# A change to a kernel

A Trainium2 kernel in raw Bass. Each change is traced through the code before it is run; then its result is given, and at the end why.

## The inputs

The reference program's inputs, by name, type and shape:

~~~text
x: float32 [8, 256, 256]
ctx_1024: float32 [8, 256, 256]
mask_BxS2_if1: int32 [8, 256]
mask_Bx1xS2_ik0: int32 [8, 1, 256]
g_xattn: float32 [4]
g_ffn: float32 [4]
L0_xattn_Wq: float32 [256, 256]
L0_xattn_Wk: float32 [256, 256]
L0_xattn_Wv: float32 [256, 256]
L0_xattn_Wcq: float32 [256, 256]
L0_xattn_Wck: float32 [256, 256]
L0_xattn_Wcv: float32 [256, 256]
L0_xattn_gamma: float32 [256]
L0_xattn_beta: float32 [256]
L0_xattn_W1: float32 [256, 256]
L0_xattn_b1: float32 [256]
L0_ffn_router_W: float32 [256, 15]
L0_ffn_router_b: float32 [15]
L0_ffn_sW1: float32 [256, 256]
L0_ffn_sb1: float32 [256]
L0_ffn_sW2: float32 [256, 256]
L0_ffn_sb2: float32 [256]
L0_ffn_eW1: float32 [15, 256, 256]
L0_ffn_eb1: float32 [15, 256]
L0_ffn_eW2: float32 [15, 256, 256]
L0_ffn_eb2: float32 [15, 256]
L1_xattn_Wq: float32 [256, 256]
L1_xattn_bq: float32 [256]
L1_xattn_Wk: float32 [256, 256]
L1_xattn_bk: float32 [256]
L1_xattn_Wv: float32 [256, 256]
L1_xattn_bv: float32 [256]
L1_xattn_Wo: float32 [256, 256]
L1_xattn_bo: float32 [256]
L1_ffn_gate_w: float32 [8, 256]
L1_ffn_expert_gate: float32 [8, 704, 256]
L1_ffn_expert_up: float32 [8, 704, 256]
L1_ffn_expert_down: float32 [8, 256, 704]
L1_ffn_shared_gate: float32 [704, 256]
L1_ffn_shared_up: float32 [704, 256]
L1_ffn_shared_down: float32 [256, 704]
L2_xattn_Wq: float32 [256, 256]
L2_xattn_bq: float32 [256]
L2_xattn_Wk: float32 [256, 256]
L2_xattn_bk: float32 [256]
L2_xattn_Wv: float32 [256, 256]
L2_xattn_bv: float32 [256]
L2_xattn_Wo: float32 [256, 256]
L2_xattn_bo: float32 [256]
L2_ffn_ln_gamma: float32 [256]
L2_ffn_ln_beta: float32 [256]
L2_ffn_Wr: float32 [8, 256]
L2_ffn_W12: float32 [8, 2048, 256]
L2_ffn_W3: float32 [8, 256, 1024]
L3_xattn_ln_gamma: float32 [256]
L3_xattn_ln_beta: float32 [256]
L3_xattn_w_q: float32 [256, 1024]
L3_xattn_w_kv: float32 [256, 2048]
L3_xattn_w_out: float32 [1024, 256]
L3_xattn_b_out: float32 [256]
L3_xattn_gate: float32 [1]
L3_ffn_shared_up: float32 [1, 256, 1024]
L3_ffn_shared_down: float32 [1, 1024, 256]
L3_ffn_routed_up: float32 [8, 256, 1024]
L3_ffn_routed_down: float32 [8, 1024, 256]
L3_ffn_router_w: float32 [256, 8]
~~~

## The kernel

This version passes the check below. Parts that the changes do not touch are left out, as marked.

~~~python
from contextlib import ExitStack
import numpy as np
import concourse.bass as bass
from concourse import mybir
from concourse.alu_op_type import AluOpType as ALU
F32 = mybir.dt.float32
F32R = mybir.dt.float32r
BF16 = mybir.dt.bfloat16
I32 = mybir.dt.int32
ACT = mybir.ActivationFunctionType
AX = mybir.AxisListType
P = 128
B = 8
S = 256
D = 256
N = B * S
T = N // P
KC = D // P
TB = S // P
BS = 128
XROWS = 64 * BS
BIG = 3.0e38
# ... lines 23 to 58 left out
        v.tensor_scalar(dst[:, t, :], src[:, t, :], st["mv"][:, t, 0:1], st["rstd"][:, t:t + 1],
                        ALU.subtract, ALU.mult)
# ... lines 61 to 65 left out
class Alloc:
# ... lines 67 to 77 left out
    def sem(self, name):
        self.sems.append(self.nc.alloc_semaphore(f"{self.name}_{name}"))
        return self.sems[-1]
def result_rows(E, K):
    return (N * K + E * (BS - 1)) // BS * BS
def moe_phase(nc, G, name, layer, E, K, FC, CG, R, NS, NRAW, EARLY, PER, glu, func, shared, w_dram, rw_dram, rb_dram=None,
# ... lines 84 to 97 left out
    UW = (2 if glu else 1) * HC
    CW = KC * UW + CG * D
# ... lines 100 to 105 left out
    NGA = 4 if LATE and glu else 8
# ... lines 107 to 118 left out
    x, ident = G["x"], G["ident"]
    tg = G["tanh_g"][:, 4 + layer:5 + layer]
    with ExitStack() as ctx:
        M = Alloc(nc, ctx, name)
        sb, ps, sem = M.sb, M.ps, M.sem
# ... lines 124 to 127 left out
        p_k, slot_r = G["p_k"], G["slot_r"]
# ... lines 129 to 139 left out
        bn, mv = (early("bn", [P, T, 6]), early("mv", [P, T, 2])) if layer == 0 else (None, G["mv"])
# ... lines 141 to 143 left out
        nT = [early(f"nT{q}", [P, KC, P]) for q in range(2)]
# ... lines 145 to 176 left out
        if LATE:
            gath = [sb(f"gath{q}", [P, K, D]) for q in range(NGA)]
        else:
            gath = [whi[:, :, :].rearrange("p r c -> p (r c)")[:, K * D * q:K * D * (q + 1)].bitcast(F32).rearrange("p (k d) -> p k d", k=K)
# ... lines 181 to 187 left out
        loaded, var_ready, rstd_ready, stats, n_ready, nt_turned, nT_ready, lg_ready = (sem(s) for s in (
# ... lines 189 to 221 left out
        def up_cols(g, k):
            at = g * CW + k * UW
            return slice(at, at + UW)
        def down_cols(g, c):
            at = g * CW + KC * UW + c * D
# ... lines 227 to 232 left out
        with nc.Block() as block:
# ... lines 234 to 280 left out
            def _(pool):
                def split_piece(u):
                    src, hi_, lo_ = pieces[u]
                    cols = raw[u % NRAW][:, 0:src.shape[1]]
# ... lines 285 to 314 left out
                if LATE:
                    at, q = loads[-1]
# ... lines 317 to 567 left out
            def _(v):
                def bc_e(a):
                    return a[:, :].rearrange("p (t o) -> p t o", o=1).broadcast_to([P, T, E])
                def moments(g):
                    if layer == 0:
                        for t in range(8 * g, 8 * g + 8):
                            v.bn_stats(bn[:, t, :], x[:, t, :])
                        v.drain()
                        for t in range(8 * g, 8 * g + 8):
                            v.bn_aggr(mv[:, t, :], bn[:, t, :])
                        v.drain()
                    r8 = slice(8 * g, 8 * g + 8)
                    v.tensor_scalar(tmp[:, r8], mv[:, r8, 1], 1e-5, None, ALU.add).then_inc(var_ready, 1)
# ... lines 581 to 929 left out
def setup_phase(nc, G, I):
    with ExitStack() as ctx:
        A = Alloc(nc, ctx, "set")
        loaded = A.sem("loaded")
        before = A.sb("before", [P, P])
# ... lines 935 to 956 left out
    G = {
        "x": A.sb("x", [P, T, D]),
        "ident": A.sb("ident", [P, P]),
        "identr": A.sb("identr", [P, P], F32R),
        "before_bf": A.sb("before_bf", [P, P], BF16),
        "ones_bf": A.sb("ones_bf", [P, P], BF16),
# ... lines 963 to 967 left out
        "p_k": [A.sb(f"p_{k}", [P, T]) for k in range(3)],
        "slot_r": A.sb("slot_r", [P, T, 3], I32),
        "tanh_g": A.sb("tanh_g", [P, 8]),
        "mv": A.sb("mv", [P, T, 2]),
# ... lines 972 to 977 left out
def moe_layer(nc, G, I, layer, jobs=(), out=None):
# ... lines 979 to 1033 left out
def load_split(nc, name, jobs, st_cols, loads=None, vector_first=None, scalar_first=None, pool_work=None):
    with ExitStack() as ctx:
        A = Alloc(nc, ctx, name)
# ... lines 1037 to 1080 left out
def wide_phase(nc, G, I, name, layer, K, rows, weights, w, inner, gate):
# ... lines 1082 to 1095 left out
    with ExitStack() as ctx:
        A = Alloc(nc, ctx, name)
        sb, ps, sem = A.sb, A.ps, A.sem
        hl = lambda n, shape: [sb(f"{n}_{h}", shape, F32R) for h in ("hi", "lo")]
        x, ident = G["x"], G["ident"]
        wq, wk, wv, wo = (w[n] for n in ("q", "k", "v", "o"))
        seen = sb("seen", [P, TB])
        tg, bo, gb, gate_sb = sb("tg", [P, 1]), sb("bo", [P, D]), sb("gb", [P, 2, D]), sb("gate", [P, 1])
        bn, mv = sb("bn", [P, T, 6]), sb("mv", [P, T, 2])
        root, root2, var, minus_half = (sb(n, [P, T]) for n in ("root", "root2", "var", "minus_half"))
        gath = sb("gath", [P, TB, K, D])
        QT, KT = hl("QT", [P, H, S]), hl("KT", [P, 8, S])
        V = hl("V", [P, TB, HD])
        n_sb = sb("n", [P, TB, D])
        nT, cT = hl("nT", [P, KC, S]), hl("cT", [P, KC, S])
# ... lines 1111 to 1118 left out
        loaded, tg_ready, cleared, c_in = (sem(n) for n in ("loaded", "tg_ready", "cleared", "c_in"))
        rows_in, rows_used, mv_ready, root_ready, biased, bo_ready = (
            sem(n) for n in ("rows_in", "rows_used", "mv_ready", "root_ready", "biased", "bo_ready"))
        s_ready, m_ready, e_done, r_done, n_done, t_ready, ph_done, pl_done, pv_done, oh_done, ol_done, out_ready = (
            sem(n) for n in ("s_ready", "m_ready", "e_done", "r_done", "n_done", "t_ready", "ph_done", "pl_done", "pv_done",
                             "oh_done", "ol_done", "out_ready"))
        n_ready, rd_ready, rd_hi, rd_done = (sem(n) for n in ("n_ready", "rd_ready", "rd_hi", "rd_done"))
        CUTS = [1, B - 1]
        PIECES = [*range(K), "stats", "means"]
        TAKE = dict(zip((*range(10 - 2 * (K - 1), 12, 2), 12, 13), PIECES))
# ... lines 1129 to 1141 left out
        def bc_t(a, n):
            return a.rearrange("p (o n) -> p o n", o=1).broadcast_to([P, TB, n])
        with nc.Block() as block:
            @block.sync
            def _(sp):
                def load_c(i, lo, nxt):
                    b = i + nxt
                    srcs = [G["ctxT"][h][b] if isinstance(b, int) else
                            G["ctxT"][h][bass.ds(sp.snap(b), 1)].rearrange("o p k s -> (o p) k s") for h in range(2)]
                    if not (isinstance(i, int) and i + nxt == 0):
                        wait_own(sp, rd_ready, i, lo, nxt - 1, "V1", 1, False)
                    for h in range(2):
                        sp.dma_start(cT[h][:, :, :].bitcast(F32), srcs[h]).then_inc(c_in, 16)
# ... lines 1155 to 1256 left out
            def _(act):
# ... lines 1258 to 1276 left out
                def round_(i, lo, turn, a, pos, kind, part):
                    bank = r_ps[pos % 2]
                    both = bank[:, :].rearrange("p (c s) -> p c s", c=2)
# ... lines 1280 to 1320 left out
            def _(v):
                def take_rows(b, piece):
                    tiles = range(TB * b, TB * b + TB)
                    if piece == 0:
                        v.wait_ge(rows_in, 16 * TB * K * (b + 1))
                    v.drain()
                    if piece == "stats":
                        for t in tiles:
                            ins = v.bn_stats(bn[:, t, :], x[:, t, :])
                    elif piece == "means":
                        for t in tiles:
                            ins = v.bn_aggr(mv[:, t, :], bn[:, t, :])
                        ins.then_inc(mv_ready, 1)
                    else:
                        for t in tiles:
                            ins = v.scalar_tensor_tensor(x[:, t, :], gath[:, t % TB, piece, :], G["p_k"][piece][:, t:t + 1], x[:, t, :], ALU.mult, ALU.add)
                        if piece == K - 1:
                            ins.then_inc(rows_used, 1)
# ... lines 1339 to 1363 left out
                def moments(b):
                    tiles = range(TB * b, TB * b + TB)
                    v.drain()
                    for t in tiles:
                        v.bn_stats(bn[:, t, :], x[:, t, :])
                    v.drain()
                    for t in tiles:
                        v.bn_aggr(G["mv"][:, t, :], bn[:, t, :])
                def residual(b, t, src):
                    if t == 0:
                        v.wait_ge(biased, b + 1)
                    xt = x[:, TB * b + t, :]
                    return v.scalar_tensor_tensor(xt, src, tg[:, 0:1], xt, ALU.mult, ALU.add)
                def round_(i, lo, a, pos, kind, part):
                    bank = r_ps[pos % 2]
                    both = bank[:, :].rearrange("p (c s) -> p c s", c=2)
# ... lines 1380 to 1385 left out
                    elif kind == "nT":
                        v.tensor_tensor(nT[1][:, part, :], bank[:, 0:S], nT[0][:, part, :].bitcast(F32), ALU.subtract).then_inc(rd_done, 1)
# ... lines 1388 to 1393 left out
                    elif kind == "kT":
                        v.tensor_tensor(KT[1][:, 2 * part:2 * part + 2, :], both, KT[0][:, 2 * part:2 * part + 2, :].bitcast(F32), ALU.subtract).then_inc(rd_done, 1)
                    else:
                        half = 512 * (kind == "V1")
                        v.tensor_tensor(V[1][:, part, half:half + 512], bank[:, :], V[0][:, part, half:half + 512].bitcast(F32), ALU.subtract).then_inc(rd_done, 1)
# ... lines 1399 to 1412 left out
                v.tensor_scalar(bo[:, :], bo[:, :], tg[:, :], None, ALU.mult).then_inc(bo_ready, 1)
# ... lines 1414 to 1443 left out
            def _(pool):
                def normalize(s):
                    pool.wait_ge(r_done, s + 1)
                    pool.tensor_tensor(p_sb[s % 4][:, :, :], p_sb[s % 4][:, :, :],
                                       ri[:, s % 4, :].rearrange("p (t o) -> p t o", o=1).broadcast_to([P, TB, S]), ALU.mult).then_inc(n_done, 1)
                def fetch(b, t):
                    if b > 0 and t == 0:
                        pool.wait_ge(rows_used, b)
                    for k in range(K):
                        pool.indirect_dma_start(out=gath[:, t, k, :], out_offset=None, in_=G["rows_y"][0:rows, :],
                                                in_offset=bass.IndirectOffsetOnAxis(ap=G["slot_r"][:, TB * b + t, k:k + 1], axis=0)
                                                ).then_inc(rows_in, 16)
                def roots(b, half):
                    r2 = slice(TB * b, TB * b + TB)
                    if half == 0:
                        pool.wait_ge(mv_ready, b + 1)
# ... lines 1460 to 1474 left out
                def norm(b, piece):
                    if piece == 0 and b == 1:
                        pool.wait_ge(rd_ready, FIRST.index(("nT", 1)) + 1)
                    elif piece == 0:
                        pool.wait_ge(rd_ready, PRO + (b - 2) * NRD + [r[1:] for r in BODY].index(("nT", 1)) + 1)
                    if piece < TB:
                        at = TB * b + piece
                        pool.tensor_scalar(n_sb[:, piece, :], x[:, at, :], mv[:, at, 0:1], root2[:, at:at + 1], ALU.subtract, ALU.mult)
                        pool.drain()
                    elif piece == TB:
                        pool.tensor_tensor(n_sb[:, :, :], n_sb[:, :, :], bc_t(gb[:, 0, :], D), ALU.mult)
                        pool.drain()
                    else:
                        pool.tensor_tensor(n_sb[:, :, :], n_sb[:, :, :], bc_t(gb[:, 1, :], D), ALU.add).then_inc(n_ready, 1)
                def add_bias(b):
                    pool.tensor_tensor(x_of(b), x_of(b), bc_t(bo[:, :], D), ALU.add).then_inc(biased, 1)
# ... lines 1491 to 1495 left out
                pool.drain().then_inc(cleared, 1)
# ... lines 1497 to 1502 left out
                pool.wait_ge(bo_ready, 1)
                for s in range(LEAD - 1):
                    normalize(s)
                for i in range(B):
                    for h in range(H):
# ... lines 1508 to 1512 left out
                        if i == 0 and h in (1, 2):
                            norm(1, 2 * h - 2)
                            norm(1, 2 * h - 1)
# ... lines 1516 to 1520 left out
                        if 0 < i < B - 1 and h in (0, 1):
                            norm(i + 1, 2 * h)
                            norm(i + 1, 2 * h + 1)
                        if h == 10:
                            add_bias(i)
def small_phase(nc, G, I, name, layer, K, rows, weights, w, mask, biases, rotary):
    H, dh, L = 16, 16, 8
    NS = B * H
    scale = 0.25
    NEG = -1.0e9 if rotary else -BIG
    QB = 384 if rotary else 512
    MC = 3 if rotary else 2
# ... lines 1533 to 1556 stand in the diff
        return 2 * b + 1 + ((kind == "k") == (b > 0))
    with ExitStack() as ctx:
        A = Alloc(nc, ctx, name)
        sb, ps, sem = A.sb, A.ps, A.sem
        hl = lambda n, shape: [sb(f"{n}_{h}", shape, F32R) for h in ("hi", "lo")]
        x, ident, identr = G["x"], G["ident"], G["identr"]
        wq, wk, wv, wo = (w[n] for n in ("q", "k", "v", "o"))
# ... lines 1564 to 1570 stand in the diff
        if rotary:
            cs = sb("cs", [P, TB, 3, 8])
            tri_f, tri, ident16 = sb("tri_f", [P, P]), sb("tri", [P, 2, P], BF16), sb("ident16", [P, P], BF16)
            bad, ok16, kq = sb("bad", [P, B, TB]), sb("ok16", [P, B, TB], BF16), sb("kq", [P, B, TB])
            dg, dgc = sb("dg", [P, B, TB, P], BF16), sb("dgc", [P, B, P], BF16)
            ind = sb("ind", [P, B, P])
            r1, r2, r3, r4 = (sb(f"turn{q}", [P, TB, D]) for q in range(4))
        n_sb = sb("n", [P, TB, D])
        nT, cT = hl("nT", [P, KC, S]), hl("cT", [P, KC, S])
        qf, kf = sb("qf", [P, TB, D]), sb("kf", [P, TB, D])
        qs, ks = (sb(n, [P, TB, H, 4, dh], F32R) for n in ("qs", "ks"))
        QT = [sb(f"QT{q}", [P, 2, H // 2, S], F32R) for q in range(2)]
        KT = [sb(f"KT{q}", [P, H // 2, S], F32R) for q in range(2)]
# ... lines 1584 to 1588 left out
        ri = sb("ri", [P, 16])
        o_sb = sb("o", [P, TB, D])
        OT = hl("OT", [P, 2, S])
        s_ps = [ps(f"s{q}", [P, 512]) for q in range(2)]
        t_ps = [ps(f"t{q}", [P, 512]) for q in range(2)]
        o_ps = [ps(f"o{q}", [P, 512]) for q in range(2)]
        r_ps = [ps(f"r{q}", [P, 512]) for q in range(2)]
        loaded, masks_in, tables_in, bo_in, c_in, row_in = (sem(n) for n in ("loaded", "masks_in", "tables_in", "bo_in", "c_in", "row_in"))
# ... lines 1597 to 1607 stand in the diff
            return bank[:, :].rearrange("p (c s) -> p c s", c=2)
        def rotate(e, b, kind, a1, a2):
            f = qf if kind == "q" else kf
            half = lambda y, i: y[:, :, :].rearrange("p t (h e d) -> p t h e d", e=2, d=8)[:, :, :, i, :]
            tab = lambda q, n: cs[:, :, q, :].rearrange("p t (o d) -> p t o d", o=1).broadcast_to([P, TB, n, 8])
            e.tensor_tensor(a1[:, :, :].rearrange("p t (h d) -> p t h d", d=8), f[:, :, :].rearrange("p t (h d) -> p t h d", d=8), tab(0, 32), ALU.mult)
# ... lines 1614 to 1617 left out
            if kind == "q":
                e.drain()
                for t in range(TB):
                    ins = e.tensor_scalar(f[:, t, :], f[:, t, :], kq[:, b, t:t + 1], None, ALU.mult)
            return ins
        def done(kind, b, part=0):
            return USED[(kind, b, part)]
        with nc.Block() as block:
            @block.sync
            def _(sp):
                def load_c(b):
                    if b > 0:
                        sp.wait_ge(rd_ready, POS[("v", b - 1, 0)] + 1)
                    for h in range(2):
# ... lines 1632 to 1640 stand in the diff
                            n = 4 * b + part
                            sp.wait_ge(mt_done, n + 1)
                            for e in range(2):
                                sp.dma_start(QT[b % 2][64 * e + 49:64 * e + 50, e, 2 * part:2 * part + 2, :].bitcast(F32),
                                             mT[n % 2][4 * e:4 * e + 4, :].bitcast(F32)).then_inc(row_in, 16)
                        if kind == "v" and b < B - 1:
                            load_c(b + 1)
            @block.tensor
            def _(pe):
                def scores(s):
                    b, h = divmod(s, H)
                    j = h // 4
                    if h % 4 == 0:
                        pe.wait_ge(rd_act, done("qT", b, j))
                        pe.wait_ge(rd_dve, done("kT", b, j))
                    if s == H:
                        pe.wait_ge(cleared, 2)
                    if s >= 2:
                        pe.wait_ge(m_done, s - 1)
                    bank, q, k = s_ps[s % 2], QT[b % 2], KT[b % 2]
                    if rotary:
# ... lines 1662 to 1668 left out
                    mm.then_inc(s_ready, 1)
                def shifted(s):
# ... lines 1671 to 1673 left out
                    if s >= 2:
                        pe.wait_ge(e_done, s - 1)
                    bank, q, k = t_ps[s % 2], QT[b % 2], KT[b % 2]
                    if rotary:
                        if s == 0:
                            pe.wait_ge(dg_done, 1)
# ... lines 1680 to 1686 left out
                    mm.then_inc(st_ready, 1)
                def values(s):
                    b, h = divmod(s, H)
                    g, half = h % 8, s // 8
                    if h == 0:
                        pe.wait_ge(rd_dve, done("v", b))
                    if g == 0 and half >= 2:
                        pe.wait_ge(on_done, half - 1)
# ... lines 1695 to 1700 left out
                    pe.wait_ge(e_done, s + 1)
# ... lines 1702 to 1706 left out
                    for i, (t, c, at) in enumerate(blocks):
                        mm = pe.matmul(out[:, t, g, :], p[:, at:at + P], v[:, c, h, :], start=(not rotary and g == 0 and i == 0),
                                       stop=(i == len(blocks) - 1), skip_group_check=True)
                    mm.then_inc(pv_done, 1)
                def project(bank, src, w_, swap=False):
                    for t in range(TB):
                        at = (1 - t if swap else t) * P
                        for k in range(KC):
                            mm = mm3(pe, bank[:, t * D:(t + 1) * D], [y[:, k, at:at + P] for y in src], [y[:, k, :] for y in w_],
                                     k == 0, k == KC - 1)
                    return mm
                def round_(kind, b, part):
                    pos = POS[(kind, b, part)]
                    bank = r_ps[pos % 2]
                    if pos >= 2:
                        before = ROUNDS[pos - 2][1:]
                        pe.wait_ge(rd_act if before[0] in ON_ACT else rd_dve, USED[before])
                    if kind == "nT":
                        pe.wait_ge(n_ready, b + 1)
                        for k in range(KC):
                            for t in range(TB):
                                mm = pe.transpose(bank[:, k * S + t * P:k * S + (t + 1) * P], n_sb[:, t, k * P:(k + 1) * P], ident[:, :])
                    elif kind == "q":
                        pe.wait_ge(rd_dve, done("nT", b))
                        mm = project(bank, nT, wq)
                    elif kind == "k":
                        pe.wait_ge(c_in, 32 * (b + 1))
                        mm = project(bank, cT, wk)
                    elif kind == "v":
# ... lines 1736 to 1742 stand in the diff
                            for t in range(TB):
                                at = c * S + (1 - t if kind == "qT" else t) * P
                                mm = pe.transpose(bank[:, at:at + P].bitcast(F32R), flat[:, t, (2 * part + c) * P:(2 * part + c + 1) * P], identr[:, :])
                    elif kind == "mt":
                        n = 4 * b + part
                        pe.wait_ge(mq_ready, n + 1)
                        mm = pe.transpose(bank[0:8, 0:P], mm_sb[n % 2][:, :, :, :].rearrange("p e a t -> p (e a t)"), ident[:, :])
                    elif kind == "OT":
                        pe.wait_ge(on_done, 2 * b + part + 1)
                        for t in range(TB):
                            mm = pe.transpose(bank[:, t * P:(t + 1) * P], o_sb[:, t, part * P:(part + 1) * P], ident[:, :])
                    else:
                        pe.wait_ge(rd_dve, done("OT", b, 1))
# ... lines 1756 to 1762 stand in the diff
                        pe.matmul(cnt[:, :, 1], G["ones_bf"][:, :], ok16[:, :, 0], start=False, stop=True, skip_group_check=True).then_inc(counted, 1)
                    if s == -8:
                        pe.wait_ge(cleared, 1)
                        if rotary:
                            pe.wait_ge(tri_ready, 1)
                    if rotary and s == -3:
                        pe.wait_ge(dg_done, 1)
                        for q in range(2):
                            pe.matmul(o_ps[q][:, :], G["ones_bf"][:, :], dgc[:, 4 * q:4 * q + 4, :], start=True, stop=True).then_inc(ind_ready, 1)
# ... lines 1772 to 1780 left out
            def _(act):
                def weights_of(s):
                    act.wait_ge(st_ready, s + 1)
                    if s >= 3:
                        act.wait_ge(pv_done, s - 2)
                    act.activation(p_sb[s % 3][:, :], t_ps[s % 2][:, 0:QB], ACT.Exp).then_inc(e_done, 1)
                def lay_hi(b, kind):
                    f, dst = (qf, qs) if kind == "q" else (kf, ks)
                    act.wait_ge(q_ready if kind == "q" else k_ready, b + 1)
                    if b > 0:
                        act.wait_ge(rd_ready, POS[(kind + "T", b - 1, 3)] + 1)
                    src = f[:, :, :].rearrange("p t (h d) -> p (t h) d", d=dh)
                    flat = dst[:, :, :, :, :].rearrange("p t h g d -> p (t h) g d")
                    src = src.rearrange("p n (o d) -> p n o d", o=1).broadcast_to([P, TB * H, 2, dh])
                    act.activation(flat[:, :, 0:2, :] if kind == "q" else flat[:, :, 0:3:2, :], src, ACT.Copy).then_inc(laid_hi, 1)
                def round_(kind, b, part):
                    pos = POS[(kind, b, part)]
                    bank = r_ps[pos % 2]
                    if kind == "nT":
                        act.wait_ge(rd_ready, pos + 1)
                        act.activation(nT[0][:, :, :], both(bank), ACT.Copy).then_inc(nT_hi, 1)
                    elif kind == "qT":
                        act.wait_ge(rd_ready, pos + 1)
                        if b >= 2:
                            act.wait_ge(st_ready, 16 * (b - 2) + 4 * part + 4)
# ... lines 1806 to 1808 left out
                    elif kind == "mt":
                        n = 4 * b + part
                        act.wait_ge(rd_ready, pos + 1)
# ... lines 1812 to 1814 left out
                        act.drain().then_inc(mt_done, 1)
                        act.drain().then_inc(rd_act, 1)
                    elif kind == "OT":
                        act.wait_ge(rd_ready, pos + 1)
                        act.activation(OT[0][:, part, :], bank[:, 0:S], ACT.Copy).then_inc(OT_hi, 1)
                act.dma_start(mi[:, :], mask).then_inc(masks_in, 16)
                if rotary:
                    act.dma_start(cs[:, :, :, :], I["rotary"]).then_inc(tables_in, 16)
                    act.dma_start(tri_f[:, :], I["causal"][:, 0, 0:P]).then_inc(tables_in, 16)
                act.dma_start(bo[:, :], weights["bo"].rearrange("(a d) -> a d", a=1).broadcast_to([P, D])).then_inc(bo_in, 16)
# ... lines 1825 to 1841 left out
            def _(v):
                def largest(s):
                    b, h = divmod(s, H)
                    n, e, a = s // 4, h % 2, h % 4 // 2
                    v.wait_ge(s_ready, s + 1)
                    if h % 4 == (3 if rotary else 0) and n >= 2:
                        v.wait_ge(rd_ready, POS[("mt", (n - 2) // 4, (n - 2) % 4)] + 1)
                    m = m3 if rotary else mm_sb[n % 2]
                    v.tensor_reduce(m[:, e, a, :], s_ps[s % 2][:, 0:QB].rearrange("p (c k) -> p c k", c=MC), AX.X, ALU.max).then_inc(m_done, 1)
                    if h % 4 == 3:
                        if rotary:
# ... lines 1853 to 1855 left out
                        v.drain().then_inc(mq_ready, 1)
                def lay_lo(b, kind):
                    f, dst = (qf, qs) if kind == "q" else (kf, ks)
                    v.wait_ge(laid_hi, turn_of(b, kind))
                    src = f[:, :, :].rearrange("p t (h d) -> p (t h) d", d=dh)
                    flat = dst[:, :, :, :, :].rearrange("p t h g d -> p (t h) g d")
                    lo, hi = (2, 0) if kind == "q" else (1, 0)
                    v.tensor_tensor(flat[:, :, lo, :], src, flat[:, :, hi, :].bitcast(F32), ALU.subtract).then_inc(laid_lo, 1)
                def normalize(half):
                    b, g = divmod(half, 2)
                    v.wait_ge(pv_done, 8 * half + 8)
                    if half >= 2:
                        v.wait_ge(rd_ready, POS[("OT", b - 1, g)] + 1)
                    o = o_ps[half % 2][:, 0:16 * (dh + 1)].rearrange("p (n c) -> p n c", c=dh + 1)
                    v.reciprocal(ri[:, :], o[:, :, dh])
                    v.drain()
                    out = o_sb[:, :, g * P:(g + 1) * P].rearrange("p t (h d) -> p t h d", d=dh)
# ... lines 1873 to 1895 stand in the diff
                    for t in tiles:
                        v.bn_stats(bn[:, t, :], x[:, t, :])
                    v.drain()
                    for t in tiles:
                        v.bn_aggr(G["mv"][:, t, :], bn[:, t, :])
                def round_(kind, b, part):
                    pos = POS[(kind, b, part)]
                    bank = r_ps[pos % 2]
                    if kind == "nT":
                        v.wait_ge(nT_hi, b + 1)
                        v.tensor_tensor(nT[1][:, :, :], both(bank), nT[0][:, :, :].bitcast(F32), ALU.subtract).then_inc(rd_dve, 1)
                    elif kind in ("q", "k"):
                        v.wait_ge(rd_ready, pos + 1)
                        f, j = (qf, 0) if kind == "q" else (kf, 1)
                        if b > 0:
                            v.wait_ge(laid_hi, turn_of(b - 1, kind))
                        v.scalar_tensor_tensor(f[:, :, :], both(bank), scale if kind == "q" else 1.0, bc_t(b3[:, j, :]), ALU.mult, ALU.add)
                        v.drain().then_inc(rd_dve, 1)
                        if rotary and b == 0 and kind == "q":
                            v.wait_ge(kq_done, 1)
                            rotate(v, 0, "q", r3, r4).then_inc(q_ready, 1)
                        elif rotary:
                            v.drain().then_inc(f_raw, 1)
                        else:
                            v.drain().then_inc(q_ready if kind == "q" else k_ready, 1)
                    elif kind == "v":
                        v.wait_ge(rd_ready, pos + 1)
                        if b >= 2:
                            v.wait_ge(pv_done, 16 * (b - 1))
                        heads = lambda a: a.rearrange("p t (h d) -> p t h d", d=dh)
                        v.tensor_tensor(vp[b % 2][:, :, :, 0:dh], heads(both(bank)), heads(bc_t(b3[:, 2, :])), ALU.add).then_inc(rd_dve, 1)
                    elif kind == "kT":
                        v.wait_ge(rd_ready, pos + 1)
                        if b >= 2:
                            v.wait_ge(st_ready, 16 * (b - 2) + 4 * part + 4)
                        v.tensor_copy(KT[b % 2][:, 2 * part:2 * part + 2, :], both(bank)).then_inc(rd_dve, 1)
                    elif kind == "OT":
                        v.wait_ge(OT_hi, 2 * b + part + 1)
# ... lines 1934 to 1946 stand in the diff
                    v.tensor_scalar(flat(bad), mi[:, :], 0.0, None, ALU.is_equal)
# ... lines 1948 to 1954 stand in the diff
                    v.drain().then_inc(kq_done, 1)
# ... lines 1956 to 1962 stand in the diff
                        v.tensor_scalar(flat(kq), flat(kq), 1.0, 0.0, ALU.add, ALU.max)
# ... lines 1964 to 1984 stand in the diff
                        moments((s - 19) // 16)
            @block.gpsimd
            def _(pool):
                def norm(b):
                    if b > 0:
                        pool.wait_ge(rd_ready, POS[("nT", b - 1, 0)] + 1)
                    r2 = slice(TB * b, TB * b + TB)
                    pool.wait_ge(mv_ready, b + 1)
                    pool.tensor_scalar(var[:, r2], mv[:, r2, 1], 1e-5, None, ALU.add)
                    pool.drain()
                    pool.tensor_tensor(rstd[:, r2], var[:, r2], minus_half[:, r2], ALU.pow)
                    pool.drain()
                    for t in range(TB):
                        at = TB * b + t
                        ins = pool.tensor_scalar(n_sb[:, t, :], x[:, at, :], mv[:, at, 0:1], rstd[:, at:at + 1], ALU.subtract, ALU.mult)
                    ins.then_inc(n_ready, 1)
                def fetch(b):
                    if b > 0:
                        pool.wait_ge(rows_used, b)
                    for t in range(TB):
                        for k in range(K):
# ... lines 2006 to 2024 stand in the diff
                        pool.memset(QT[q][64 - 64 * e:128 - 64 * e, e, :, :].bitcast(F32), 0.0)
                fetch(0)
                pool.memset(minus_half[:, :], -0.5)
                for y in (qs, ks):
                    pool.memset(y[:, :, :, 3, :].bitcast(F32), 0.0)
                pool.drain()
                if not rotary:
                    pool.memset(qs[:, :, :, 3, 0].bitcast(F32), 1.0)
                pool.memset(ks[:, :, :, 3, 1].bitcast(F32), 1.0)
                for q in range(2):
                    pool.memset(vp[q][:, :, :, dh].rearrange("p c h -> p (c h)"), 1.0)
                pool.drain()
# ... lines 2037 to 2054 stand in the diff
                    if rotary:
                        turn_in(b, "q")
                        turn_in(b, "k")
# ... lines 2058 to 2067 stand in the diff
        return {"q": I["L1_Wq"], "k": I["L1_Wk"], "v": I["L1_Wv"], "o": I["L1_Wo"], "bo": I["L1_xattn_bo"]}
    if layer == 2:
        return {"q": I["L2_xattn_Wq"], "k": I["L2_xattn_Wk"], "v": I["L2_xattn_Wv"], "o": I["L2_Wo"], "bo": I["L2_xattn_bo"]}
    return {"q": I["L3_xattn_w_q"], "k": I["L3_w_k"], "v": I["L3_w_v"], "o": I["L3_xattn_w_out"], "bo": I["L3_xattn_b_out"]}
def attention_layer(nc, G, I, layer, w=None):
    if layer == 0:
# ... lines 2074 to 2082 left out
def single_phase(nc, G, I, name, weights, rows):
# ... lines 2084 to 2087 left out
    PRODUCTS = ["nT", "QT", "KT", "cT", "V", "S", "cKT", "pT", "A", "cV", "hT", "cQT", "cS", "cpT", "cA", "h2T", "F"]
    NP = len(PRODUCTS)
    at = PRODUCTS.index
    SPLIT = [p for p in PRODUCTS if p not in ("S", "A", "cS", "cA", "F")]
    NK = T // NT
    when = lambda k, name: k // 2 * NP + {"n": at("cA") + 0.5 - NP, "tail": NP + at("QT") + 0.5}.get(name, at(name) if name in PRODUCTS else 0)
    ORDER = sorted(((when(k, name), k, name) for k in range(NK) for name in ["n", "tail", *PRODUCTS]), key=lambda s: s[:2])
    ROWS = {"hT": 1, "h2T": 2}
    with ExitStack() as ctx:
        A = Alloc(nc, ctx, name)
        sb, sem = A.sb, A.sem
        hl = lambda n, shape: [sb(f"{n}_{h}", shape, F32R) for h in ("hi", "lo")]
        x, ident, tg = G["x"], G["ident"], G["tanh_g"][:, 0:1]
# ... lines 2101 to 2110 left out
        xT, QT, KT, V, pT, cT = (hl_u(n) for n in ("xT", "QT", "KT", "V", "pT", "cT"))
        c_raw, h2_sb = per("c_raw", [P, NT, D]), per("h2", [P, NT, D])
        st_n = [{n: sb(f"n_{n}{u}", shape) for n, shape in (("bn", [P, 4, 6]), ("mv", [P, 4, 2]), ("rstd", [P, 4]), ("tmp", [P, 4]), ("nb", [P, 4]))} for u in U]
        nm, rs, ri = (per(n, [P, NT]) for n in ("nm", "rs", "ri"))
        st = [{"bn": sb(f"bn{u}", [P, 4, 6]), "mv": sb(f"mv{u}", [P, 4, 2]), "rstd": sb(f"rstd{u}", [P, 4]), "tmp": sb(f"tmp{u}", [P, 4])} for u in U]
# ... lines 2116 to 2118 left out
        per_sem = lambda n: [sem(f"{n}{u}") for u in U]
        var_ready, rstd_ready, product, hi_done, used, n_stats, n_ready, rows_ready, m_ready, e_ready, c_in, c_out, gated, unit_done = (
            per_sem(n) for n in ("var_ready", "rstd_ready", "product", "hi_done", "used", "n_stats", "n_ready", "rows_ready", "m_ready", "e_ready", "c_in", "c_out", "gated", "unit_done"))
        loaded = sem("loaded")
# ... lines 2123 to 2129 left out
        with nc.Block() as block:
            @block.sync
            def _(sp):
                for dst, src in zip((gamma, beta, b1), rows):
                    sp.dma_start(dst[:, :], src.rearrange("(a d) -> a d", a=1).broadcast_to([P, D])).then_inc(loaded, 16)
# ... lines 2135 to 2139 left out
        def store_c(sp, k):
            sp.wait_ge(used[k % 2], k // 2 * NP + at("cT") + 1)
# ... lines 2142 to 2144 left out
        with nc.Block() as block:
            @block.sync
            def _(sp):
                for k in range(T // NT):
                    u = k % 2
                    if k >= 2:
                        sp.wait_ge(product[u], (k // 2 - 1) * NP + at("cT") + 1)
# ... lines 2152 to 2158 left out
            def _(pe):
# ... lines 2160 to 2183 left out
                for _, k, name in ORDER:
                    u, i = k % 2, k // 2
                    if name in PRODUCTS:
                        if name == "nT":
                            before(u, i, name, None)
                            pe.wait_ge(n_ready[u], i + 1)
# ... lines 2190 to 2228 left out
            def _(act):
                for _, k, name in ORDER:
                    u, i = k % 2, k // 2
                    if name == "n":
# ... lines 2233 to 2236 left out
                        ins.then_inc(n_ready[u], 1)
                    if name in PRODUCTS:
                        if name in SPLIT:
                            if name == "cT" and k >= 2:
                                act.wait_ge(c_out[u], i * 64)
                            act.wait_ge(product[u], i * NP + at(name) + 1)
# ... lines 2243 to 2252 left out
            def _(v):
# ... lines 2254 to 2263 left out
                def norm(u, dst, src):
                    s = st[u]
                    statistics(u, s, src, 1e-3)
                    for t in range(NT):
                        v.scalar_tensor_tensor(src[:, t, :], src[:, t, :], s["mv"][:, t, 0:1], gamma[:, :], ALU.subtract, ALU.mult)
                    v.drain()
                    v.wait_ge(rstd_ready[u], roots[u])
                    for t in range(NT):
                        ins = v.scalar_tensor_tensor(dst[:, t, :], src[:, t, :], s["rstd"][:, t:t + 1], beta[:, :], ALU.mult, ALU.add)
                    return ins
                for _, k, name in ORDER:
# ... lines 2275 to 2284 left out
                    else:
                        src = bank(u, i, name)
                        tiles = rows4(src[:, :, :])
# ... lines 2288 to 2343 left out
        G = globals_of(nc, Alloc(nc, ctx, "g"))
# ... lines 2345 to 2351 left out
        moe_layer(nc, G, I, 3, out=out)
# ... lines 2353 to 2357 left out
    I = {name[3:]: nc.dram_tensor(name, a.shape, mybir.dt.from_np(a.dtype), kind="ExternalInput").ap()
         for name, a in arrays.items()}
# ... lines 2360 to 2363 left out
~~~

## The check

Each version is built for the chip and then run in the instruction-level simulator with its race detector on. The run must end, and the outputs must be finite and agree with the reference within bounds. A version can fail by a data race, a semaphore race, a deadlock, NaN or inf, wrong values, a read of memory that it has not written, or a refusal by the build. The simulator fills memory that was never written with NaN and refuses most reads of bytes that still belong to an earlier tile.

## Change 1, to the kernel above

~~~diff
--- before.py
+++ after.py
@@ -1533,24 +1533,18 @@
     plan = [(-11, "nT", 0), (-10, "q", 0), (-9, "k", 0), (1, "v", 0), (2, "qT", 0), (4, "kT", 0), (8, "qT", 1), (9, "kT", 1),
             (11, "qT", 2), (12, "kT", 2), (13, "qT", 3), (14, "kT", 3), (13, "mt", 0), (17, "mt", 1), (21, "mt", 2), (25, "mt", 3),
             (26, "OT", 0), (34, "OT", 1), (35, "out", 0)]
-    own = [{("k", 0): -14, ("v", 0): -13, **{("kT", j): -12 for j in range(4)}, ("nT", 0): -10, ("q", 0): -9, ("v", 1): 1},
+    own = [{("k", 0): -12, ("v", 0): -11, ("nT", 0): -10, ("q", 0): -9, ("v", 1): 1},
            {("nT", 0): -7, ("q", 0): -6, ("k", 0): -5, ("qT", 0): 5, ("kT", 0): 6}] + [{}] * (B - 2)
     ROUNDS = sorted(((16 * (b - 1) + own[b].get((kind, part), at), kind, b, part) for b in range(B) for at, kind, part in plan),
                     key=lambda r: r[0])
     POS = {r[1:]: i for i, r in enumerate(ROUNDS)}
-    LAY = {(16 * (b - 1) + (-2 if (kind == "q") == (b > 0) else -1) + 5 * (b == 1)): (b, kind) for b in range(B) for kind in ("q", "k")
-           if (b, kind) != (0, "k")} | {-28: (0, "k")}
+    LAY = {(16 * (b - 1) + (-2 if (kind == "q") == (b > 0) else -1) + 5 * (b == 1)): (b, kind) for b in range(B) for kind in ("q", "k")}
     ON_ACT = ("qT", "mt")
     USED = {}
     for r in ROUNDS:
         USED[r[1:]] = 1 + sum((k in ON_ACT) == (r[1] in ON_ACT) for k, _, _ in USED)
     FIRST, LAST = ROUNDS[0][0], ROUNDS[-1][0] + 1
-    TAKE = {}
-    for b in range(B):
-        for q, piece in enumerate([*range(K), "stats", "means"]):
-            off = -20 if K == 2 else (-21, -20, -19, -16, -16)[q] if b == 2 else (-26, -25, -19, -16, -16)[q]
-            at = (-29, -11)[b] if b < 2 else 16 * (b - 1) + off
-            TAKE.setdefault(at, []).append((b, piece))
+    TAKE = [-27, -11, *(16 * (b - 1) - 20 for b in range(2, B))]
     def rounds_at(s):
         return [r[1:] for r in ROUNDS if r[0] == s]
     def turn_of(b, kind):
@@ -1564,7 +1558,6 @@
         bn, mv = sb("bn", [P, T, 6]), sb("mv", [P, T, 2])
         rstd, var, minus_half = (sb(n, [P, T]) for n in ("rstd", "var", "minus_half"))
         gath = sb("gath", [P, TB, K, D])
-        biased, bo_ready, km_ready = sem("biased"), sem("bo_ready"), sem("km_ready")
         tg, bo, b3 = sb("tg", [P, 1]), sb("bo", [P, D]), sb("b3", [P, 3, D])
         mi = sb("mi", [P, B * TB], I32)
         km = sb("km", [P, B * TB])
@@ -1597,11 +1590,11 @@
         rows_in, rows_used, mv_ready = (sem(n) for n in ("rows_in", "rows_used", "mv_ready"))
         masked, counted, kq_done, dg_done, ind_ready, ind_done = (
             sem(n) for n in ("masked", "counted", "kq_done", "dg_done", "ind_ready", "ind_done"))
-        n_ready, aux_q, aux_k, f_raw, q_ready, k_ready, laid_hi, laid_lo = (
-            sem(n) for n in ("n_ready", "aux_q", "aux_k", "f_raw", "q_ready", "k_ready", "laid_hi", "laid_lo"))
+        n_ready, aux_done, f_raw, q_ready, k_ready, laid_hi, laid_lo = (
+            sem(n) for n in ("n_ready", "aux_done", "f_raw", "q_ready", "k_ready", "laid_hi", "laid_lo"))
         tri_ready, cleared, rd_ready, rd_act, rd_dve, nT_hi, OT_hi = (sem(n) for n in ("tri_ready", "cleared", "rd_ready", "rd_act", "rd_dve", "nT_hi", "OT_hi"))
-        s_ready, m_done, mq_ready, mt_done, st_ready, e_done, pv_done, on_done = (
-            sem(n) for n in ("s_ready", "m_done", "mq_ready", "mt_done", "st_ready", "e_done", "pv_done", "on_done"))
+        s_ready, m_done, mq_ready, mt_done, st_ready, e_done, pv_done, on_done, x_done = (
+            sem(n) for n in ("s_ready", "m_done", "mq_ready", "mt_done", "st_ready", "e_done", "pv_done", "on_done", "x_done"))
         def bc_t(a):
             return a.rearrange("p (o n) -> p o n", o=1).broadcast_to([P, TB, D])
         def both(bank):
@@ -1632,9 +1625,9 @@
                         sp.dma_start(cT[h][:, :, :].bitcast(F32), G["ctxT"][h][b]).then_inc(c_in, 16)
                 def row(dst, src):
                     sp.dma_start(dst, src.rearrange("(a d) -> a d", a=1).broadcast_to([P, D])).then_inc(loaded, 16)
+                load_c(0)
                 for q in (1, 2, 0):
                     row(b3[:, q, :], biases[q])
-                load_c(0)
                 for s in range(FIRST, LAST):
                     for kind, b, part in rounds_at(s):
                         if kind == "mt":
@@ -1736,7 +1729,7 @@
                         mm = project(bank, cT, wv)
                     elif kind in ("qT", "kT"):
                         if part == 0:
-                            pe.wait_ge(aux_q if kind == "qT" else aux_k, b + 1)
+                            pe.wait_ge(aux_done, b + 1)
                             pe.wait_ge(laid_lo, turn_of(b, kind[0]))
                         flat = (qs if kind == "qT" else ks)[:, :, :, :, :].rearrange("p t h g d -> p t (h g d)")
                         for c in range(2):
@@ -1756,7 +1749,7 @@
                         mm = project(bank, OT, wo, swap=True)
                     mm.then_inc(rd_ready, 1)
                 for s in range(FIRST, max(LAST, NS + 2)):
-                    if rotary and s == -28:
+                    if rotary and s == -26:
                         pe.wait_ge(masked, 1)
                         cnt = t_ps[0][:, 0:B * TB].rearrange("p (b t) -> p b t", t=TB)
                         pe.matmul(cnt, G["before_bf"][:, :], ok16[:, :, :], start=True, stop=False, skip_group_check=True)
@@ -1873,23 +1866,20 @@
                     o4 = o_ps[half % 2][:, 0:16 * (dh + 1)].rearrange("p (t h c) -> p t h c", t=2, h=8)
                     r4 = ri[:, :].rearrange("p (t h o) -> p t h o", t=2, o=1).broadcast_to([P, 2, 8, dh])
                     v.tensor_tensor(out, o4[:, :, :, 0:dh], r4, ALU.mult).then_inc(on_done, 1)
-                def take_rows(b, piece):
-                    tiles = range(TB * b, TB * b + TB)
-                    if piece == 0:
-                        v.wait_ge(rows_in, 16 * TB * K * (b + 1))
-                    v.drain()
-                    if piece == "stats":
-                        for t in tiles:
-                            ins = v.bn_stats(bn[:, t, :], x[:, t, :])
-                    elif piece == "means":
-                        for t in tiles:
-                            ins = v.bn_aggr(mv[:, t, :], bn[:, t, :])
-                        ins.then_inc(mv_ready, 1)
-                    else:
-                        for t in tiles:
-                            ins = v.scalar_tensor_tensor(x[:, t, :], gath[:, t % TB, piece, :], G["p_k"][piece][:, t:t + 1], x[:, t, :], ALU.mult, ALU.add)
-                        if piece == K - 1:
-                            ins.then_inc(rows_used, 1)
+                def take_rows(b):
+                    v.wait_ge(rows_in, 16 * TB * K * (b + 1))
+                    for k in range(K):
+                        for t in range(TB):
+                            at = TB * b + t
+                            v.scalar_tensor_tensor(x[:, at, :], gath[:, t, k, :], G["p_k"][k][:, at:at + 1], x[:, at, :], ALU.mult, ALU.add)
+                        v.drain()
+                    v.drain().then_inc(rows_used, 1)
+                    for t in range(TB * b, TB * b + TB):
+                        v.bn_stats(bn[:, t, :], x[:, t, :])
+                    v.drain()
+                    for t in range(TB * b, TB * b + TB):
+                        ins = v.bn_aggr(mv[:, t, :], bn[:, t, :])
+                    ins.then_inc(mv_ready, 1)
                 def moments(b):
                     tiles = range(TB * b, TB * b + TB)
                     v.drain()
@@ -1934,13 +1924,11 @@
                         v.tensor_tensor(OT[1][:, part, :], bank[:, 0:S], OT[0][:, part, :].bitcast(F32), ALU.subtract).then_inc(rd_dve, 1)
                     elif kind == "out":
                         v.wait_ge(rd_ready, pos + 1)
-                        v.wait_ge(biased, b + 1)
                         xb = x[:, TB * b:TB * b + TB, :]
-                        v.scalar_tensor_tensor(xb, both(bank), tg[:, 0:1], xb, ALU.mult, ALU.add).then_inc(rd_dve, 1)
+                        v.scalar_tensor_tensor(xb, both(bank), tg[:, 0:1], xb, ALU.mult, ALU.add)
+                        v.drain().then_inc(rd_dve, 1)
+                        v.drain().then_inc(x_done, 1)
                 v.tensor_copy(tg[:, :], G["tanh_g"][:, layer:layer + 1])
-                for e in range(2):
-                    v.memset(QT[0][64 - 64 * e:128 - 64 * e, e, :, :].bitcast(F32), 0.0)
-                v.drain().then_inc(cleared, 1)
                 v.wait_ge(masks_in, 16)
                 if rotary:
                     flat = lambda y: y[:, :, :].rearrange("p b t -> p (b t)")
@@ -1948,7 +1936,7 @@
                     v.drain()
                     v.tensor_scalar(flat(ok16), flat(bad), -1.0, 1.0, ALU.mult, ALU.add)
                     v.drain().then_inc(masked, 1)
-                v.tensor_scalar(km[:, :], mi[:, :], 0.0, NEG, ALU.is_equal, ALU.mult).then_inc(km_ready, 1)
+                v.tensor_scalar(km[:, :], mi[:, :], 0.0, NEG, ALU.is_equal, ALU.mult)
                 v.wait_ge(loaded, 48)
                 v.tensor_scalar(b3[:, 0, :], b3[:, 0, :], scale, None, ALU.mult)
                 if not rotary:
@@ -1956,7 +1944,7 @@
                 for s in range(FIRST, max(LAST, NS + 2)):
                     if 0 <= s + L < NS:
                         largest(s + L)
-                    if rotary and s == -28:
+                    if rotary and s == -26:
                         v.wait_ge(counted, 1)
                         v.tensor_tensor(flat(kq), t_ps[0][:, 0:B * TB], flat(bad), ALU.subtract)
                         v.drain()
@@ -1964,21 +1952,15 @@
                         v.drain()
                         v.tensor_scalar(flat(kq), flat(kq), 1.0, None, ALU.min)
                         v.drain().then_inc(kq_done, 1)
-                    if s == -12:
+                    if s == 0:
                         v.wait_ge(bo_in, 16)
-                        v.tensor_scalar(bo[:, :], bo[:, :], tg[:, :], None, ALU.mult).then_inc(bo_ready, 1)
-                    if rotary and s == -10:
-                        v.tensor_tensor(dg[:, :, :, :].rearrange("p b t k -> p (b t) k"), ident[:, :].rearrange("p (o k) -> p o k", o=1).broadcast_to([P, B * TB, P]),
-                                        flat(kq).rearrange("p (n o) -> p n o", o=1).broadcast_to([P, B * TB, P]), ALU.mult)
-                        v.drain()
-                        v.tensor_tensor(dgc[:, :, :], ident[:, :].rearrange("p (o k) -> p o k", o=1).broadcast_to([P, B, P]), dg[:, :, 0, :], ALU.subtract)
-                        v.drain().then_inc(dg_done, 1)
+                        v.tensor_scalar(bo[:, :], bo[:, :], tg[:, :], None, ALU.mult)
                     if s in LAY:
                         lay_lo(*LAY[s])
                     for r in rounds_at(s):
                         round_(*r)
-                    for piece in TAKE.get(s, ()):
-                        take_rows(*piece)
+                    if s in TAKE:
+                        take_rows(TAKE.index(s))
                     if s >= 9 and (s - 9) % 8 == 0 and (s - 9) // 8 < 2 * B:
                         normalize((s - 9) // 8)
                     if s >= 19 and s % 16 == 3:
@@ -2006,19 +1988,19 @@
                             pool.indirect_dma_start(out=gath[:, t, k, :], out_offset=None, in_=G["rows_y"][0:rows, :],
                                                     in_offset=bass.IndirectOffsetOnAxis(ap=G["slot_r"][:, TB * b + t, k:k + 1], axis=0)
                                                     ).then_inc(rows_in, 16)
-                def aux(b, kind):
+                def aux(b):
                     if b > 0:
-                        pool.wait_ge(rd_ready, POS[(kind + "T", b - 1, 3)] + 1)
+                        pool.wait_ge(rd_ready, POS[("kT", b - 1, 3)] + 1)
                     for t in range(TB):
                         cols = lambda y: y[:, TB * b + t:TB * b + t + 1].broadcast_to([P, H])
-                        if kind == "k":
-                            pool.tensor_copy(ks[:, t, :, 3, 0], cols(km))
-                        elif rotary:
+                        if rotary:
                             pool.tensor_copy(qs[:, t, :, 3, 0], kq[:, b, t:t + 1].broadcast_to([P, H]))
-                    pool.drain().then_inc(aux_q if kind == "q" else aux_k, 1)
+                        pool.tensor_copy(ks[:, t, :, 3, 0], cols(km))
+                    pool.drain().then_inc(aux_done, 1)
                 def add_bias(b):
+                    pool.wait_ge(x_done, b + 1)
                     xb = x[:, TB * b:TB * b + TB, :]
-                    pool.tensor_tensor(xb, xb, bc_t(bo[:, :]), ALU.add).then_inc(biased, 1)
+                    pool.tensor_tensor(xb, xb, bc_t(bo[:, :]), ALU.add)
                 def clear(q):
                     for e in range(2):
                         pool.drain()
@@ -2037,18 +2019,24 @@
                 def turn_in(b, kind):
                     pool.wait_ge(f_raw, 2 * b + (kind == "k"))
                     rotate(pool, b, kind, r1, r2).then_inc(q_ready if kind == "q" else k_ready, 1)
-                pool.wait_ge(km_ready, 1)
-                aux(0, "k")
+                norm(0)
+                pool.wait_ge(kq_done, 1)
+                aux(0)
                 if rotary:
                     pool.wait_ge(tables_in, 32)
                     turn_in(0, "k")
-                norm(0)
-                pool.wait_ge(kq_done, 1)
-                aux(0, "q")
                 fetch(1)
+                clear(0)
+                pool.drain().then_inc(cleared, 1)
+                if rotary:
+                    for b in range(B):
+                        for t in range(TB):
+                            pool.tensor_scalar(dg[:, b, t, :], ident[:, :], kq[:, b, t:t + 1], None, ALU.mult)
+                    pool.drain()
+                    for b in range(B):
+                        pool.tensor_tensor(dgc[:, b, :], ident[:, :], dg[:, b, 0, :], ALU.subtract)
+                    pool.drain().then_inc(dg_done, 1)
                 norm(1)
-                pool.wait_ge(bo_ready, 1)
-                add_bias(0)
                 for b in range(1, B):
                     if b < B - 1:
                         fetch(b + 1)
@@ -2058,10 +2046,12 @@
                     if b == 1:
                         clear(1)
                         pool.drain().then_inc(cleared, 1)
-                    aux(b, "q")
-                    aux(b, "k")
                     if b < B - 1:
                         norm(b + 1)
+                    aux(b)
+                    if b >= 2:
+                        add_bias(b - 2)
+                for b in (B - 2, B - 1):
                     add_bias(b)
 def head_sources(I, layer):
     if layer == 1:
~~~

### Trace

1. The hunks, in diff order.
 - Plan: the `own` entries for b=0 move k to -12 and v to -11, and the four early `kT` entries go. LAY loses its -28 special case. TAKE becomes a list of steps.
 - Semaphores: `biased`, `bo_ready`, `km_ready`, `aux_q` and `aux_k` go; `aux_done` and `x_done` come.
 - sync: `load_c(0)` is issued before the `b3` rows.
 - PE: the `qT`/`kT` wait becomes `aux_done`; the count matmuls move from -28 to -26.
 - Vector: `take_rows` is whole per b; `out` drops the `biased` wait and adds two drains; the QT[0] clearing, `dg` and `dgc` leave; `bo` scaling moves to s=0.
 - Pool: `aux` is merged; `add_bias` waits for `x_done`; `norm(0)` comes before the table wait; `clear(0)`, `dg` and `dgc` arrive; `add_bias` calls move later.

2. Plan steps for b=0, at 16·(-1)+at: k -28, v -27, nT -26, q -25, qT0 -14, kT0 -12, qT1 -8, kT1 -7, qT2 -5, kT2 -4, qT3 -3, kT3 -2. FIRST is -28. With L=8, `scores(0)` falls at about s=-8, after kT0. `scores(4)` at -4 needs kT1 (-7), `scores(8)` at 0 needs kT2 (-4), `scores(12)` at 4 needs kT3 (-2). Every producer comes earlier in the plan.

3. LAY against `turn_of`. For b=0, k is at -18 and q at -17, and `turn_of` gives k 1 and q 2. For b=1, q is at 3 and k at 4, with turns 3 and 4; the b=1 transposes sit at 5 and 6. For b=2 they are 14 and 15, with turns 5 and 6. The counts match the order.

4. Does the start deadlock? Vector at -27 runs `take_rows(0)`, which needs only `fetch(0)`'s 16·2·K on `rows_in`. It raises `mv_ready` to 1, which releases `norm(0)`. PE at -26 waits `masked`, raised before the vector loop, and then raises `counted`. Vector at -26 waits `counted` before its rounds, while PE issues the count matmuls before its nT. `kq_done` follows, so `aux(0)` runs. `turn_in(0,"k")` needs `f_raw` 1, raised by the k round at -28. No cycle appears.

5. Middle Pool trips. In the b=1 trip, `norm(2)` needs `mv_ready` 3 from TAKE[2] = -4, and `aux(1)` needs kT(0,3) at -2; PE first wants `aux_done` 2 at s=5. `clear(1)` brings `cleared` to 2 before PE reaches `scores(16)` at s=8. In the b=2 trip, `add_bias(0)` waits for `x_done` 1 from out(0) at s=19, after `aux(2)`, which PE needs at 18. In the b=3 trip, f_raw for q is at 22 and lay at 30, after s=19. The last trips wait for `x_done` 7 and 8 with nothing left behind them. Slots and waits stay feasible.

6. Does `km` still reach Pool without `km_ready`? Vector writes `km` before `v.drain().then_inc(kq_done, 1)` in either branch, and Pool does `pool.wait_ge(kq_done, 1)` before `aux(0)`. That line closes it. Likewise `dg` on Pool reads `kq` after `kq_done`, and PE at -3 waits `dg_done`, raised after a drain.

7. The clear of QT[0] covers partitions 64-128 for e=0 and 0-64 for e=1, and ends with `pool.drain().then_inc(cleared, 1)`. PE waits `cleared` 1 at s=-8. The rows the sync DMA writes, 64e+49, lie in the other half for each e. Disjoint.

8. The tables. Vector's `rotate(v, 0, "q", r3, r4)` reads `cs`, but Pool's `tables_in` wait now comes after `norm(0)`, so the old path through `n_ready` no longer carries it. ScalarE may wait for `tables_in` in its left-out lines and pass the order on by `nT_hi`. Those lines are not shown, so this stays undecided.

9. `bo`: scaled on Vector at s=0. The first Pool read follows `x_done` 1 at s=19, raised by a later drain on the same Vector queue. Ordered, without `bo_ready`.

10. The bias and `x`. Formerly Pool added the bias first and raised `biased`; `out` waited for `biased` b+1, so everything after it on Vector saw biased rows. Now `out` writes `xb`, drains, and does `v.drain().then_inc(x_done, 1)`. Pool then reads and writes the same `x[:, TB*b:TB*b+TB, :]` in `pool.tensor_tensor(xb, xb, bc_t(bo[:, :]), ALU.add)`, with no increment after it.

11. Who else touches those tiles? The vector loop keeps `moments((s - 19) // 16)` for s>=19 with s%16 == 3. out(b) stands at 16(b-1)+35 = 16b+19, and `moments(b)` stands at the same s=16b+19, after the rounds. For b=0 both are at s=19, tiles 0 and 1. `moments` has only `v.drain()` before `v.bn_stats(bn[:, t, :], x[:, t, :])`; a drain on Vector does not wait for Pool.

12. Does any line order the two at s=19? Pool has finished `aux(2)` and stands at `x_done` 1 or reaches it later. After that increment Vector goes on to `normalize` if due: (19-9)%8 = 2, so none; then `moments(0)` reads `x`. Pool's write of the same tiles waits for `x_done` 1 and nothing after `bn_stats`. No semaphore runs from Pool's add to Vector, nor from `moments` to the add. The Trainium skill's architecture overview says the engines run in parallel and synchronize only through semaphores. For b=7, out(7) and `moments(7)` at s=131 meet the final `add_bias(7)` the same way. The question stays open: this is an unordered read and write of SBUF.

13. Consequence for values: `moments` feeds `G["mv"]`, which the next MoE layer uses. Where Vector reads first, the statistics lack the bias. That is a second symptom of the same fault, later than the race itself.

14. Weighing. The early schedule, counts and moved writers close. The missing order between `add_bias` and `moments` holds on every schedule and for every b, and is met in the first `small_phase`. A race report is forecast, with wrong statistics behind it; the table read of step 8 would fall in the same class.

Verdict before the run: it fails with a data race (chance of passing: 4 in 100).

### Result

The version failed with a data race.

~~~text
RaceCondition: Single-core race (core 0)
READ(g_x) without proper synchronization with prior op WRITE(g_x) which is Pool instruction #251, but this READ is only synchronized with Pool instructions through #250.
Prior Instruction I-14496 :  PL TensorTensor wait:S[att1_x_done]>=1 out=[dt.float32@g_x_set:[[4096, 128], [1, 512]]] in=[dt.float32@g_x_set:[[4096, 128], [1, 512]], dt.float32@att1_bo_set:[[256, 128], [0, 2], [1, 256]]] op=AluOpType.add 
Current Instruction I-13559 : DVE BNStats out=[dt.float32@att1_bn_set:[[96, 128], [1, 6]]] in=[dt.float32@g_x_set:[[4096, 128], [1, 256]]] 
~~~

## Trying a fix

Step 12 found it: Pool #251, TensorTensor I-14496 waiting `x_done`>=1, is `add_bias(0)`; DVE BNStats I-13559 is `moments`, synchronized only through Pool #250. An increment on the add must release `moments`. Step 8's possibly lost order on `cs` gets its own wait.

~~~diff
--- before.py
+++ after.py
@@ -1594,6 +1594,6 @@
             sem(n) for n in ("n_ready", "aux_done", "f_raw", "q_ready", "k_ready", "laid_hi", "laid_lo"))
         tri_ready, cleared, rd_ready, rd_act, rd_dve, nT_hi, OT_hi = (sem(n) for n in ("tri_ready", "cleared", "rd_ready", "rd_act", "rd_dve", "nT_hi", "OT_hi"))
-        s_ready, m_done, mq_ready, mt_done, st_ready, e_done, pv_done, on_done, x_done = (
-            sem(n) for n in ("s_ready", "m_done", "mq_ready", "mt_done", "st_ready", "e_done", "pv_done", "on_done", "x_done"))
+        s_ready, m_done, mq_ready, mt_done, st_ready, e_done, pv_done, on_done, x_done, biased = (
+            sem(n) for n in ("s_ready", "m_done", "mq_ready", "mt_done", "st_ready", "e_done", "pv_done", "on_done", "x_done", "biased"))
         def bc_t(a):
             return a.rearrange("p (o n) -> p o n", o=1).broadcast_to([P, TB, D])
@@ -1882,4 +1882,5 @@
                     ins.then_inc(mv_ready, 1)
                 def moments(b):
+                    v.wait_ge(biased, b + 1)
                     tiles = range(TB * b, TB * b + TB)
                     v.drain()
@@ -1904,4 +1905,5 @@
                         if rotary and b == 0 and kind == "q":
                             v.wait_ge(kq_done, 1)
+                            v.wait_ge(tables_in, 32)
                             rotate(v, 0, "q", r3, r4).then_inc(q_ready, 1)
                         elif rotary:
@@ -2001,5 +2003,5 @@
                     pool.wait_ge(x_done, b + 1)
                     xb = x[:, TB * b:TB * b + TB, :]
-                    pool.tensor_tensor(xb, xb, bc_t(bo[:, :]), ALU.add)
+                    pool.tensor_tensor(xb, xb, bc_t(bo[:, :]), ALU.add).then_inc(biased, 1)
                 def clear(q):
                     for e in range(2):
~~~

Pool adds the bias in order 0 to 7, so `biased` b+1 proves the rows `moments(b)` reads are final. The new wait could deadlock, but before `add_bias(b)` Pool needs nothing from Vector later than `out(b)`: `norm(b + 3)` takes `mv_ready` at step 16b+12, and `out(b)` is at 16b+19. Both `tables_in` transfers are issued before ScalarE's loop. One semaphore returns where five went. A fault in unprinted lines remains the main risk. Chance of passing: 84 in 100.

The patched version passed the check.

The run confirms that `biased` orders the add before `moments` in every batch and that no deadlock follows; no chip ran the patched version. This cures the fault and keeps the late bias; Vector now waits for Pool's add at 16b+19, before `moments(b)`. The `tables_in` wait rests on left-out ScalarE lines: it may be order that already stood.

## Why change 1 failed

The deciding rule is in the Trainium skill's architecture overview: engines run in parallel and meet only through semaphores. Before the change Pool's add came first, `out` waited `biased` b+1, and `moments` followed on the same queue. With that order gone, a chip could compute `G["mv"]` from rows without, or partly without, the bias (not run).

The trace in hindsight. The forecast before the first run was right, by the cause the message shows. Steps 10 to 12 decided it. Recounted, the plan steps, the `LAY` turns, 16b+19 and s=131 for b=7 hold.

Step 13's second symptom, statistics without the bias, cannot arise in the patched version, whose `moments` waits for `biased`. On step 8, the patched version adds a wait there, so its pass does not tell whether the order was missing. Steps 4 and 5 found no deadlock, and the run bears them out, since the patched version keeps those lines and ran to its end.

To carry over. When an update of a shared buffer moves behind another engine's use of it, list each access of those bytes on other engines and find the chain of semaphores that orders it against the moved update; a drain on the other engine alone is not one. Here the add stayed on Pool; what moved was its place, behind `out`.
